# A change to a kernel

A Trainium2 kernel in Tile for eight cores. Each change is traced through the code before it is run; then its result is given, and at the end why.

## The inputs

From the reference program:

~~~python
kernel_name = 'mk_macaron_d1_jaxref_r8_39ad1c'
~~~

The reference program's inputs, by name, type and shape, before any split over the cores:

~~~text
L0_attn_x: bfloat16 [2, 1024, 128]
L0_attn_Wq: bfloat16 [128, 128]
L0_attn_Wk: bfloat16 [128, 128]
L0_attn_Wv: bfloat16 [128, 128]
L0_attn_Wb: bfloat16 [128, 4]
L0_attn_qc_w: bfloat16 [128, 4]
L0_attn_kc_w: bfloat16 [128, 4]
L0_attn_vc_w: bfloat16 [128, 4]
L0_attn_fir_s: bfloat16 [4, 32, 3]
L0_attn_fir_l: bfloat16 [4, 32, 31]
L0_attn_gW1: bfloat16 [640, 64]
L0_attn_gb1: bfloat16 [64]
L0_attn_gW2: bfloat16 [64, 4]
L0_attn_gb2: bfloat16 [4]
L0_attn_temp: bfloat16 [4]
L0_attn_eps_floor: bfloat16 [4, 4]
L0_attn_onorm_w: bfloat16 [32]
L0_attn_Wo: bfloat16 [128, 128]
L0_ffn_gate_w: bfloat16 [128, 8]
L0_ffn_gate_b: bfloat16 [8]
L0_ffn_w1: bfloat16 [8, 128, 512]
L0_ffn_b1: bfloat16 [8, 512]
L0_ffn_w2: bfloat16 [8, 512, 128]
L0_ffn_b2: bfloat16 [8, 128]
~~~

## The kernel

This version passes the check below. Parts that the changes do not touch are left out, as marked.

~~~python
import contextlib
import ml_dtypes
import numpy as np
import concourse.bass as bass
from concourse.libnrt import CoreAddress, get_dma_mask_from_physical, logical_to_physical_core_id
from concourse import mybir
from concourse.kernels.custom_comms.mesh import tile_mesh_allgather_device
A = mybir.ActivationFunctionType
O = mybir.AluOpType
X = mybir.AxisListType.X
f32 = mybir.dt.float32
bf = mybir.dt.bfloat16
GROUPS = [list(range(8))]
HALO = 33
NT = 256 + HALO
ND = 1
NM = 8 - ND
PDT = f32
def input_shard_spec():
    return {}
def _consts():
    i = np.arange(128)
    ident = np.eye(128)
    jj = i[:, None] % 32
    cc = np.arange(32)[None, :]
    c64 = np.arange(64)[None, :]
    blk = (i[:, None] % 64) // 32 == c64 // 32
# ... lines 28 to 33 left out
    for k in range(384):
        br, kind = k // 96, (k % 96) // 32
        if kind == 0:
            mean[k, br] = 1.0 / 32
        else:
            ind[k, br, kind - 1, :] = 1.0
    ind = ind.reshape(3, 128, 32).transpose(1, 0, 2).reshape(128, 96)
# ... lines 41 to 47 left out
    for e in range(8):
        ee[e, e, :] = 1.0
    p0 = 1.0 * (jj == cc)
    cb = np.concatenate([ident, mmask, amask, p0, headm, ind, mean, sm], 1)
    ce = np.concatenate([ee[:8].reshape(8, 1024), np.tile(np.arange(8)[:, None] / 16.0, (1, 128))], 1)
    cr = np.concatenate([i[:64, None] == i[None, :] % 32, i[:64, None] == i[None, :] % 64], 1)
    cf = np.concatenate([ident, np.tile(np.arange(8)[None] / 16.0, (128, 1))], 1)
# ... lines 55 to 61 left out
def kernel(tc, ins, outs):
# ... lines 63 to 65 left out
    V, S, G, PE, SP = nc.vector, nc.scalar, nc.gpsimd, nc.tensor, nc.sync
# ... lines 67 to 73 left out
    with st:
# ... lines 75 to 77 left out
        def T(shape, dt, name):
            return sb.tile(shape, dt, name=name)
        def PS(name, dt=f32, tag="b", bufs=None):
            bufs = bufs or (3 if tag in "bh" else 2)
            return ps.tile([128, 512 if dt == f32 else 1024], dt, name=name, tag=tag, bufs=bufs)
        def after(i):
            return tc.issue_after(i.ins)
        NCB = cb_np.shape[1]
        NCF = cf_np.shape[1]
# ... lines 87 to 100 left out
        def ldw1(eng, e0, e1):
            eng.dma_start(out=w1[:, e0:e1, :], in_=W1[e0:e1].rearrange("e d h -> d e h"))
        def ldw2(eng, e0, e1):
            eng.dma_start(out=w2[:, e0:e1].rearrange("p e c d -> p e (c d)"), in_=W2[e0:e1].rearrange("e (p c) d -> p e (c d)", c=4))
        pid = SP.partition_id()
        vpid = V.partition_id()
        S.dma_start(out=cf[:], in_=cfd[:, :])
        S.dma_start(out=gwb[:], in_=ins["L0_ffn_gate_w"][:, :])
        S.dma_start(out=b1z[:8, :], in_=ins["L0_ffn_b1"][:, :])
        ldw1(S, 0, 2)
        S.dma_start(out=gbb[:], in_=ins["L0_ffn_gate_b"][:].unsqueeze(0))
        xin = T([128, 3, 128], bf, "xin")
        V.memset(xin[:, 2, :], 0.0)
        SP.dma_start(out=xin[:, 0:2, :], in_=x[bass.ds(pid * 256, 256), :].rearrange("(p n) d -> p n d", p=128))
        SP.dma_start(out=xin[:HALO, 2, :], in_=x[bass.ds(((pid + 7) % 8) * 256 + 223, HALO), :])
        cw = T([128, 3, 4], bf, "cw")
        wqkv = T([128, 3, 128], bf, "wqkv")
        for k, n in enumerate("qkv"):
            SP.dma_start(out=cw[:, k, :], in_=ins["L0_attn_" + n + "c_w"][:, :])
        ldw1(SP, 2, 4)
        for k, n in enumerate("qkv"):
            SP.dma_start(out=wqkv[:, k, :], in_=ins["L0_attn_W" + n][:, :])
        ee = T([128, 9, 128], bf, "ee")
        G.memset(ee[:], 0.0)
        SP.dma_start(out=ee[:8].rearrange("p a b -> p (a b)"), in_=ced[:, :])
        SP.dma_start(out=b2[:8, :], in_=ins["L0_ffn_b2"][:, :])
        ldw1(SP, 4, 8)
        ldw2(SP, 0, 4)
        ldw2(SP, 4, 8)
        cr = T([64, 256], bf, "cr")
        SP.dma_start(out=cb[:], in_=cbd[:, :])
        core = T([128, 8], f32, "core")
        SP.dma_start(out=core[:], in_=cored[bass.ds(pid, 1), :, :].rearrange("o p k -> p (o k)"))
        off = [0]
        def cut(n, rows=128):
            ap = cb[:rows, off[0] : off[0] + n]
            off[0] += n
            return ap
# ... lines 139 to 154 left out
        wb = T([128, 4], bf, "wb")
        SP.dma_start(out=fw[:, 0:3], in_=ins["L0_attn_fir_s"][:, :, :].rearrange("h d k -> (h d) k"))
        SP.dma_start(out=fw[:, 3:34], in_=ins["L0_attn_fir_l"][:, :, :].rearrange("h d k -> (h d) k"))
        gw1x = T([128, 64], bf, "gw1x")
        gw1s = T([128, 3, 64], bf, "gw1s")
        gw1b = T([32, 4, 64], bf, "gw1b")
        gW1 = ins["L0_attn_gW1"]
        SP.dma_start(out=gw1s[:], in_=gW1[128:512, :].rearrange("(n p) k -> p n k", p=128))
        SP.dma_start(out=gw1b[:], in_=gW1[512:640, :].rearrange("(r d) k -> d r k", d=32))
        SP.dma_start(out=gw2s[:], in_=ins["L0_attn_gW2"][:, :])
        SP.dma_start(out=cr[:], in_=crd[:, :])
        SP.dma_start(out=rowb[:, 0:64], in_=ins["L0_attn_gb1"][:].unsqueeze(0))
        SP.dma_start(out=rowb[:, 64:68], in_=ins["L0_attn_gb2"][:].unsqueeze(0))
        SP.dma_start(out=rowb[:, 68:72], in_=ins["L0_attn_temp"][:].unsqueeze(0))
        SP.dma_start(out=rowb[:, 72:88], in_=ins["L0_attn_eps_floor"][:, :].rearrange("h r -> (h r)").unsqueeze(0))
        SP.dma_start(out=rowb[:, 88:120], in_=ins["L0_attn_onorm_w"][:].unsqueeze(0))
        SP.dma_start(out=gw1x[:], in_=gW1[0:128, :])
        SP.dma_start(out=wb[:], in_=ins["L0_attn_Wb"][:, :])
        wo = T([128, 128], bf, "wo")
        SP.dma_start(out=wo[:], in_=ins["L0_attn_Wo"][:, :])
        eps5 = T([128, 1], f32, "eps5")
        V.memset(eps5[:], 1e-5)
# ... lines 177 to 190 left out
        def dum(n, N=512, tag="b"):
            pwm = PS("pwm", tag=tag)
            for _ in range(n):
                i = PE.matmul(pwm[:, 0:N], lhsT=hot[:, 0:128], rhs=hot[:, 0:N], start=True, stop=True)
            return i
# ... lines 196 to 233 left out
        def ffn(nm, xt, nt, acc, fin=None, mid=None):
            C_ = [0, 128, 256][:nt]
            N = 256 + (HALO if nt == 3 else 0)
            M = 128 * nt
            f1 = nt == 3
            B8 = [128, nt, 8]
            ptr = PS(nm + "ptr", bf if f1 else f32, tag="g")
            xf = T([128, M], f32, nm + "xf")
            pl = PS(nm + "pl", tag="g")
# ... lines 243 to 246 left out
            def tr(t):
                PE.transpose(ptr[:, C_[t] : C_[t] + 128], xt[:, t, :], identb[:] if f1 else identf)
            def gate(t):
                PE.matmul(pl[:, 8 * t : 8 * t + 8], lhsT=xf[:, C_[t] : C_[t] + 128], rhs=gw[:], start=True, stop=True)
            def norm(t):
                V.tensor_scalar(xq[:, t, :], xt[:, t, :], mv[:, t, 0:1], rs[:, t : t + 1], op0=O.subtract, op1=O.mult)
                P = min(128, N - C_[t])
                PE.transpose(ptq[:, C_[t] : C_[t] + P], xq[:P, t, :], identb[:P, :P])
            def logit(t):
                V.scalar_tensor_tensor(lg[:, t, :], pl[:, 8 * t : 8 * t + 8], rs[:, t : t + 1], gb[:], op0=O.mult, op1=O.add)
# ... lines 257 to 259 left out
            if f1:
# ... lines 261 to 298 left out
                dum(3)
            else:
                mv, rs = layernorm(nm, [(xt[:, t, :], 128) for t in range(nt)], nt)
                with after(lnp[-1]):
# ... lines 303 to 327 left out
            for c in range(4):
                if c == 3:
                    if f1:
                        dum(2, tag="h")
                        folds1(0)
                        folds1(1)
                    else:
                        dum(3, 256, tag="h")
                    for t in range(nt):
# ... lines 337 to 350 left out
            def mask(e):
                V.scalar_tensor_tensor(xm[:, e, :], pmk[:, :N], (ND + e) / 16.0, xb[:], op0=O.is_equal, op1=O.mult)
            for e in range(2):
                mask(e)
            for c in range(4):
                p1m.append(PS(nm + "p1m", tag="b" if c < 3 else "h"))
                PE.matmul(p1m[c][:, :N], lhsT=b1c[:, c, :], rhs=selT[:, :N], start=True, stop=False)
            den = T(B8, f32, nm + "den")
# ... lines 359 to 399 left out
            def accum(p2s, ts, e0, e1):
                for e in range(e0, e1):
                    for p2, t in zip(p2s, ts):
                        ap = p2[:, 128 * (e - e0) : 128 * (e - e0) + 128]
                        if t == 1 and e in ((1, 2, 3) if f1 else (1, 2, 3, 4)):
                            yh = sb.tile([128, 128], f32, name=nm + "yh", tag="yh", bufs=4)
# ... lines 406 to 408 left out
                            side.append(yh)
                        else:
                            dst = fin if fin is not None and e == 7 else acc
                            V.scalar_tensor_tensor(dst[:, t, :], ap, wg[:, t, e : e + 1], acc[:, t, :], op0=O.mult, op1=O.add)
            pb2 = PS(nm + "pb2", tag="g")
            p2 = PS(nm + "p2", tag="h")
# ... lines 415 to 421 left out
            for k, (a, b) in enumerate(((1, 3), (3, 5), (5, 7), (7, 8))):
                tags = (["h", "g"], ["b"] * 2, ["h"] * 2, ["b"] * 2)[k]
                q = [PS(nm + "p2", tag=tags[t]) for t in range(2)]
                tt = (1, 0) if k == 2 and not f1 else (0, 1)
                for c, t in [(c, t) for c in range(4) for t in range(2)] if k == 0 else [(c, t) for t in tt for c in range(4)]:
                    PE.matmul(q[t][:, 0 : 128 * (b - a)], lhsT=h[:, c, C_[t] : C_[t] + 128], rhs=w2[:, a:b, c, :], start=c == 0, stop=c == 3)
                if k == 2 and f1:
# ... lines 429 to 472 left out
        def folds0():
            for k in range(3):
                G.tensor_tensor(dg[:, 4 * k : 4 * k + 4], identb[:].unsqueeze(1).broadcast_to([128, 4, 128]), cw[:, k, :].unsqueeze(2).broadcast_to([128, 4, 128]), op=O.mult)
        cwx = T([128, 3, 512], bf, "cwx")
        def folds1(k):
            pk = PS("pfold", tag="h")
            PE.matmul(pk[:], lhsT=ones, rhs=dg[:, 4 * k : 4 * k + 4, :].rearrange("p a b -> p (a b)"), start=True, stop=True)
            S.activation(cwx[:, k, :], pk[:], A.Copy)
            G.tensor_tensor(wf[:, :, k, :], cwx[:, k, :].rearrange("p (a b) -> p a b", a=4), wqkv[:, k, :].unsqueeze(1).broadcast_to([128, 4, 128]), op=O.mult)
        def foldfd(a, b):
            G.tensor_tensor(fd[:, a:b], identb[:].unsqueeze(1).broadcast_to([128, b - a, 128]), fw[:, a:b].unsqueeze(2).broadcast_to([128, b - a, 128]), op=O.mult)
        wse = T([32, 64], bf, "wse")
        wde = T([4, 2, 64], bf, "wde")
        def folds2r():
            G.tensor_copy(rowd[:, 0, :].rearrange("p (a b) -> p a b", a=2), rowb[:, 0:64].unsqueeze(1).broadcast_to([1, 2, 64]))
            G.tensor_copy(rowd[:, 1, :].rearrange("p (a b) -> p a b", a=4), rowb[:, 88:120].unsqueeze(1).broadcast_to([1, 4, 32]))
            G.tensor_copy(gw1d[:], gw1x[:].unsqueeze(1).broadcast_to([128, 2, 64]))
# ... lines 490 to 508 left out
        def folds2a():
            pst, pso = pss_
            S.activation(wse[:], pst[:32, 256:320], A.Copy)
            S.activation(wde[:].rearrange("p a b -> p (a b)"), pst[:4, 320:448], A.Copy)
            S.activation(wbm[:], pst[:, 0:256].rearrange("p (a b) -> p a b", a=4), A.Copy)
            S.activation(sm4[:, 0:30], pso[:, 0:30], A.Copy)
        def folds2e():
            V.tensor_scalar(rt[:], sm4[:, 4:8], 0.2, 10.0, op0=O.max, op1=O.min)
            V.reciprocal(rt[:], rt[:])
            G.tensor_tensor(wbd[:, 3], wbm[:, 3:4, :].broadcast_to([128, 4, 64]), headm.unsqueeze(2).broadcast_to([128, 4, 64]), op=O.mult)
# ... lines 519 to 533 left out
        def mid0():
            folds0()
        def mid2():
            folds2r()
            foldfd(8, 17)
            foldfd(17, 26)
            foldfd(26, 34)
        def mid1():
            foldfd(0, 8)
        with tc.manual_schedule(engines={mybir.EngineType.PE, mybir.EngineType.Pool, mybir.EngineType.DVE}):
# ... lines 544 to 550 left out
            xnb = T([128, 3, 128], bf, "xnb")
            pa = PS("pa", bf)
            pah = PS("pah", bf)
            xT = T([128, NT], bf, "xT")
            for t in range(2):
                V.tensor_scalar(xnb[:, t, :], x1[:, t, :], mv[:, t, 0:1], rs[:, t : t + 1], op0=O.subtract, op1=O.mult)
                PE.transpose(pa[:, 128 * t : 128 * t + 128], xnb[:, t, :], ident)
            V.tensor_scalar(xnb[:HALO, 2, :], xh, mv[:HALO, 2, 0:1], rs[:HALO, 2:3], op0=O.subtract, op1=O.mult)
            PE.transpose(pah[:, 0:HALO], xnb[:HALO, 2, :], ident[:HALO, :HALO])
            dum(1)
            V.tensor_copy(xT[:, HALO:].rearrange("c (p n) -> c n p", n=2), pa[:, 0:256].rearrange("c (n p) -> c n p", n=2))
            V.tensor_scalar(xT[:, 0:HALO], pah[:, 0:HALO], core[:, 0:1], None, op0=O.mult)
            folds2e()
        def hold(ap):
            pwm = PS("pwm")
            n = ap.shape[-1]
            PE.matmul(pwm[:, 0:n], lhsT=identf, rhs=ap, start=True, stop=True)
        def zero(p, n):
            PE.matmul(p[:, 0:n], lhsT=warm[:, 0:128], rhs=warm[:, 0:n], start=True, stop=False, skip_group_check=True)
        def hb(ap):
            return ap.unsqueeze(2).broadcast_to([128, 4, 32])
        def hv(ap):
            return ap.rearrange("p (h d) -> p h d", h=4)
        def hv2(ap):
            return ap.rearrange("p t (h d) -> p t h d", h=4)
        def hb2(ap):
            return ap.unsqueeze(3).broadcast_to([128, 2, 4, 32])
        H4 = [slice(32 * h, 32 * h + 32) for h in range(4)]
        DG = [(r, (r + k) % 4) for k in range(4) for r in range(4)]
        with tc.manual_schedule(engines={mybir.EngineType.PE, mybir.EngineType.DVE, mybir.EngineType.Activation, mybir.EngineType.Pool}):
            NV = NT - 3
# ... lines 582 to 612 left out
            def fir(n):
                for j in range(taps[0], min(34, taps[0] + n)):
                    if j < 3:
                        PE.matmul(pf[:, 0:256], lhsT=fd[:, j, :], rhs=vT[:, 28 + j : 284 + j], start=j == 0, stop=j == 2)
                    else:
                        PE.matmul(pf[:, 256:512], lhsT=fd[:, j, :], rhs=vT[:, j - 3 : j + 253], start=j == 3, stop=j == 33)
                taps[0] = min(34, taps[0] + n)
# ... lines 620 to 646 left out
            for q, src in enumerate((kn, kb)):
# ... lines 648 to 650 left out
                if not q:
                    S.activation(kkT[:, q].rearrange("p b c -> p (b c)"), pk[:, 0:256], A.Copy)
                else:
                    V.tensor_copy(kkT[:, q].rearrange("p b c -> p (b c)"), pk[:, 0:256])
            fir(3)
            def xpand(E, dst, src):
                E.tensor_tensor(dst, src.unsqueeze(2).broadcast_to([128, 4, 4, 32]), headm.unsqueeze(1).unsqueeze(3).broadcast_to([128, 4, 4, 32]), op=O.mult)
            stt = T([128, 2, 4, 2, 4], f32, "stt")
            G.memset(stt[:], 1.0)
# ... lines 660 to 666 left out
            for h in range(4):
# ... lines 668 to 678 left out
                if h == 0:
                    zc = T([128, 2, 2, 64], bf, "zc")
                    S.activation(zc[:], pgv, A.Copy)
                    G.tensor_tensor(z0[:, :, :, h, :], zc[:], mm, op=O.mult)
                else:
                    V.tensor_tensor(z0[:, :, :, h, :], pgv, mm, op=O.mult)
            for t in range(2):
# ... lines 686 to 696 left out
            def gatmm(h):
                pgat[h] = PS("pgat", tag="b" if h else "h")
                for t in range(2):
                    PE.matmul(pgat[h][:, 128 * t : 128 * t + 128], lhsT=kkT[H4[h], 0, t, :], rhs=qT[H4[h], t, :], start=True, stop=True, tile_position=(32 * h, 0))
            def gat(h):
                pav = pgat[h][:, 0:256].rearrange("p (t d) -> p t d", t=2)
                V.tensor_tensor(amx[:, :, h, :], pav, amask.unsqueeze(1).broadcast_to([128, 2, 128]), op=O.mult)
# ... lines 704 to 708 left out
            for k in range(5):
                if k < 4:
                    for t in range(2):
# ... lines 712 to 714 left out
                        pmv = pm[:, 0:512].rearrange("p (a h d) -> p a h d", a=2, h=4)
                        for a in range(2 if k < 3 else 1):
                            for h in range(4):
                                for r in range(2):
# ... lines 719 to 721 left out
                        elif t == 0:
                            V.tensor_copy(zn[:], pmv)
                        else:
                            S.activation(zn[:], pmv, A.Copy)
                for t in range(2):
# ... lines 727 to 730 left out
                    if t == 0 and k == 4:
                        V.tensor_copy(yb[t][k + 1][:], pyv[t])
                    else:
                        S.activation(yb[t][k + 1][:], pyv[t], A.Copy)
                if k < 4:
# ... lines 736 to 748 left out
            for t in range(2):
# ... lines 750 to 752 left out
                if t == 0:
                    V.tensor_scalar(an[t][:].rearrange("p a b -> p (a b)"), pA[:, 0:128], -1.0, None, op0=O.mult)
                else:
                    al = S.activation(an[t][:].rearrange("p a b -> p (a b)"), pA[:, 0:128], A.Copy, scale=-1.0)
            pw_ = PS("pw_")
# ... lines 758 to 784 left out
            def red(t, k):
                src = (bsq, br)[k][:, t, 0:2, :].rearrange("p r (h d) -> p r h d", h=4)
                V.tensor_reduce(stt[:, t, 0:2, k, :], src, axis=X, op=(O.add, O.max)[k])
# ... lines 788 to 791 left out
                PE.matmul(pSv[:, t, 0:32], lhsT=ident, rhs=p0, start=False, stop=False, skip_group_check=True)
            for r in range(4):
                for t in range(2):
                    for h in range(4):
                        PE.matmul(pSv[H4[h], t, 32:64], lhsT=knx[:, t, h, r, :], rhs=uw[t][:, h, 0, :], start=False, stop=False, skip_group_check=True)
                for t in range(2):
                    for h in range(4):
                        if r == 0:
                            PE.matmul(pSv[H4[h], t, 0:32], lhsT=an[t][H4[h], r, :], rhs=p0[H4[h], :], start=False, stop=False, tile_position=(32 * h, 32 * h), skip_group_check=True)
                        else:
                            PE.matmul(pSv[H4[h], t, :], lhsT=an[t][H4[h], r, :], rhs=sk[r][H4[h], t, :], start=False, stop=r == 3, tile_position=(32 * h, 32 * h), skip_group_check=True)
                V.tensor_copy(sk[r + 1][:], pSv)
                n = 2 if r < 3 else 1
                G.tensor_tensor(sbd[r + 1][:, 0:n], sk[r + 1][:, 0:n, 32:64].unsqueeze(2).broadcast_to([128, n, 4, 32]), headm.unsqueeze(1).unsqueeze(3).broadcast_to([128, n, 4, 32]), op=O.mult)
                fill(r)
                if r == 0:
                    for t in range(2):
                        for k in range(2):
                            PE.transpose(pbr[:, 256 * t + 128 * k : 256 * t + 128 * k + 128], brT[:, k, 128 * t : 128 * t + 128], ident)
                    S.activation(br[:, :, 0:2, :], pbr[:, 0:512].rearrange("p (t k c) -> p t k c", t=2, k=2), A.Copy)
                    S.activation(bsq[:, :, 0:2, :], br[:, :, 0:2, :], A.Square)
                if r == 1:
                    V.tensor_tensor(qh[:].rearrange("p a b -> p (a b)"), qT[:].rearrange("p a b -> p (a b)"), pw_[:, 0:256], op=O.subtract)
                if r == 2:
                    red(0, 1)
            s4 = sk[4]
            p1T = T([128, 32], bf, "p1T")
            V.transpose(p1T[:], s4[:, 1, 0:32])
            pmsg = PS("pmsg")
            zero(pmsg, 64)
            PE.matmul(pmsg[:, 32:64], lhsT=ident, rhs=s4[:, 1, 32:64], start=False, stop=False, skip_group_check=True)
            for h in range(4):
                PE.matmul(pmsg[H4[h], 0:32], lhsT=s4[H4[h], 0, 0:32], rhs=p1T[H4[h], :], start=False, stop=True, tile_position=(32 * h, 32 * h), skip_group_check=True)
                PE.matmul(pmsg[H4[h], 32:64], lhsT=p1T[H4[h], :], rhs=s4[H4[h], 0, 32:64], start=False, stop=True, tile_position=(32 * h, 32 * h), skip_group_check=True)
            mine = T([128, 64], bf, "mine")
            V.tensor_copy(mine[:], pmsg[:, 0:64])
            red(1, 1)
            red(0, 0)
            red(1, 0)
            V.tensor_scalar(stt[:, :, :, 0, :], stt[:, :, :, 0, :], 1.0 / 32, 1e-8, op0=O.mult, op1=O.max)
            tile_mesh_allgather_device(tc, ev[:, 3:11, :], mine[:], "R P F -> S P R F", replica_groups=GROUPS)
            prt = PS("prt")
            prv = prt[:, 0:256].rearrange("p (t c) -> p t c", t=2)
            for t in (1, 0):
                PE.matmul(prv[:, t, 0:32], lhsT=ident, rhs=qh[:, t, 0:32], start=True, stop=True)
            for t in (1, 0):
                for r in range(1, 4):
                    for h in range(4):
                        PE.matmul(prv[H4[h], t, H4[r]], lhsT=sk[r][H4[h], t, 0:32], rhs=qh[H4[h], t, H4[r]], start=True, stop=True, tile_position=(32 * h, 32 * h))
            rT = T([128, 2, 128], bf, "rT")
            r1b = T([128, 128], bf, "r1b")
            S.activation(r1b[:], prv[:, 1, :], A.Copy)
            S.activation(rT[:, 0, :], prv[:, 0, :], A.Copy)
            for t in range(2):
                for r in range(1, 4):
                    PE.matmul(ptk[H4[r], t, :], lhsT=qh[:, t, H4[r]], rhs=sbd[r][:, t].rearrange("p a b -> p (a b)"), start=False, stop=False, skip_group_check=True)
            for t in range(2):
                for r in range(1, 4):
                    PE.matmul(pot_[:, t, H4[r]], lhsT=sbd[r][:, t].rearrange("p a b -> p (a b)"), rhs=qh[:, t, H4[r]], start=False, stop=False, skip_group_check=True)
            s4q = sbd[4][:, 0].rearrange("p a b -> p (a b)")
            PE.matmul(pot_[:, 1, :], lhsT=s4q, rhs=r1b[:], start=False, stop=False, skip_group_check=True)
            PE.matmul(ptk[:, 1, :], lhsT=r1b[:], rhs=s4q, start=False, stop=False, skip_group_check=True)
            pr1 = PS("pr1")
            for h in range(4):
                PE.matmul(pr1[H4[h], 0:128], lhsT=s4[H4[h], 0, 0:32], rhs=r1b[H4[h], :], start=True, stop=True, tile_position=(32 * h, 32 * h))
            S.activation(rT[:, 1, :], pr1[:, 0:128], A.Copy)
            S.activation(stt[:, :, :, 0, :], stt[:, :, :, 0, :], A.Sqrt)
            for r, hf in ((0, 0), (0, 1), (1, 0)):
                PE.matmul(pg_[hf], lhsT=wbd[:, r, 2 * hf : 2 * hf + 2, :].rearrange("p a b -> p (a b)"), rhs=brT[:, r, :], start=False, stop=False, skip_group_check=True)
            pss = PS("pss")
            for t in range(2):
                PE.transpose(pss[:32, 128 * t : 128 * t + 128], stt[:, t].rearrange("p a b c -> p (a b c)"), identf)
            PE.matmul(pg_[1], lhsT=wbd[:, 1, 2:4, :].rearrange("p a b -> p (a b)"), rhs=brT[:, 1, :], start=False, stop=False, skip_group_check=True)
            stT = T([32, 256], bf, "stT")
            S.activation(stT[:], pss[:32, 0:256], A.Copy)
            def wstm(hf):
                PE.matmul(pg_[hf], lhsT=wst[:, 2 * hf : 2 * hf + 2, :].rearrange("p a b -> p (a b)"), rhs=stT[:], start=False, stop=False, skip_group_check=True)
            em = T([128, 3, 64], bf, "em")
            V.tensor_tensor(em[:], ev[:, bass.ds(vpid, 3), :], core[:, 1:4].unsqueeze(2).broadcast_to([128, 3, 64]), op=O.mult)
            sj = em[:, 0, 32:64]
            for j in range(2):
                px = PS("px")
                PE.matmul(px[:, 0:32], lhsT=ident, rhs=em[:, j + 1, 32:64], start=True, stop=False, skip_group_check=True)
                for h in range(4):
                    PE.matmul(px[H4[h], 0:32], lhsT=em[H4[h], j + 1, 0:32], rhs=sj[H4[h]], start=False, stop=True, tile_position=(32 * h, 32 * h), skip_group_check=True)
                if j == 0:
                    sn = T([128, 32], bf, "sin0")
                    V.tensor_copy(sn[:], px[:, 0:32])
                    sj = sn[:]
                wstm(j)
            sbd_in = T([128, 4, 32], bf, "sbd_in")
            V.tensor_tensor(sbd_in[:], px[:, 0:32].unsqueeze(1).broadcast_to([128, 4, 32]), headm.unsqueeze(2).broadcast_to([128, 4, 32]), op=O.mult)
            sinb = sbd_in[:].rearrange("p a b -> p (a b)")
            PE.matmul(po[:, 0:256], lhsT=sinb, rhs=rT[:].rearrange("p a b -> p (a b)"), start=False, stop=True, skip_group_check=True)
            for t in range(2):
                PE.matmul(ptk[:, t, :], lhsT=rT[:, t, :], rhs=sinb, start=False, stop=True, skip_group_check=True)
            sqT = T([128, 256], bf, "sqT")
            i = S.activation(sqT[:], po[:, 0:256], A.Square)
            S.activation(brT[:, 2, :], po[:, 0:256], A.Copy)
            mxd = T([128, 2, 4], f32, "mxd")
            V.tensor_reduce(mxd[:], hv2(ptk), axis=X, op=O.max)
            psd = PS("psd")
            PE.matmul(psd[:4, 0:256], lhsT=headm, rhs=sqT[:], start=True, stop=True)
            sdr = T([4, 256], f32, "sdr")
            i = S.activation(sdr[:], psd[:4, 0:256], A.Sqrt, scale=1.0 / 32)
            S.preload_act_table(A.Gelu)
            pmx = PS("pmx")
            for t in range(2):
                PE.transpose(pmx[:4, 128 * t : 128 * t + 128], mxd[:, t, :], identf)
            V.tensor_scalar(sdm[:4, :], sdr[:], 1e-4, None, op0=O.max)
            V.tensor_copy(sdm[32:36, :], pmx[:4, 0:256])
            for hf in range(2):
                PE.matmul(pg_[hf], lhsT=wbd[:, 2, 2 * hf : 2 * hf + 2, :].rearrange("p a b -> p (a b)"), rhs=brT[:, 2, :], start=False, stop=False, skip_group_check=True)
            for hf in range(2):
                PE.matmul(pg_[hf], lhsT=wsd[:, 2 * hf : 2 * hf + 2, :].rearrange("p a b -> p (a b)"), rhs=sdm[:], start=False, stop=True, skip_group_check=True)
            hm = T([128, 2, 256], bf, "hm")
            for hf in range(2):
                S.activation(hm[:, hf, :], pg_[hf], A.Gelu, bias=gb1)
            S.activation(br[:, :, 2, :], ptk, A.Copy)
            plg = PS("plg")
            PE.matmul(plg[:, 0:32], lhsT=onesf[:], rhs=b2t[0:1].rearrange("p a b -> p (a b)").unsqueeze(1).broadcast_to([1, 2, 16]), start=True, stop=False, skip_group_check=True)
            for t in range(2):
                for hf in range(2):
                    PE.matmul(plg[:, 16 * t + 8 * hf : 16 * t + 8 * hf + 8], lhsT=hm[:, hf, 128 * t : 128 * t + 128], rhs=gw2bd[:, hf].rearrange("p a b -> p (a b)"), start=False, stop=True, skip_group_check=True)
            dum(6)
            l = T([128, 8, 4], f32, "l")
            lp = plg[:, 0:32].rearrange("p (h r) -> p h r", r=4)
            mx = T([128, 8], f32, "mx")
            def b4(ap):
                return ap.unsqueeze(2).broadcast_to([128, 8, 4])
            V.tensor_reduce(mx[:], lp, axis=X, op=O.max)
            V.tensor_tensor(l[:], lp, b4(mx[:]), op=O.subtract)
            th = T([128, 8, 4], f32, "th")
            i = S.activation(th[:], l[:], A.Tanh, scale=0.5)
            S.preload_act_table(A.Sqrt)
            den = T([128, 8, 4], f32, "den")
            V.tensor_scalar(den[:], th[:], -1.0, 1.0, op0=O.mult, op1=O.add)
            V.reciprocal(den[:], den[:])
            ex = T([128, 8, 4], f32, "ex")
            V.scalar_tensor_tensor(ex[:], th[:], 1.0, den[:], op0=O.add, op1=O.mult)
            sx = T([128, 8], f32, "sx")
            V.tensor_reduce(sx[:], ex[:], axis=X, op=O.add)
            hold(sx[:])
            dum(4)
            fs = T([128, 8, 4], f32, "fs")
            V.tensor_tensor(fs[:].rearrange("p (t h) r -> p t h r", t=2), flr[:].rearrange("p (a b) -> p a b", a=4).unsqueeze(1).broadcast_to([128, 2, 4, 4]), sx[:].rearrange("p (t h) -> p t h", t=2).unsqueeze(3).broadcast_to([128, 2, 4, 4]), op=O.mult)
            V.tensor_tensor(ex[:], ex[:], fs[:], op=O.max)
            ws = T([128, 8], f32, "ws")
            we = T([128, 8], f32, "we")
            om = T([128, 2, 4, 128], f32, "om")
            oo = T([128, 2, 128], f32, "oo")
            ot = T([128, 2, 2, 128], f32, "ot")
            o2 = T([128, 2, 128], f32, "o2")
            os_ = T([128, 2, 4], f32, "os")
            onn = T([128, 2, 128], bf, "onn")
            pot = PS("pot", bf)
            oT = T([128, 256], bf, "oT")
            pat = PS("pat")
            x2 = T([128, 2, 128], f32, "x2")
            def wmul(E, t, r0, r1):
                n = r1 - r0
                wv = ex[:, 4 * t : 4 * t + 4, r0:r1].rearrange("p h r -> p r h").unsqueeze(3).broadcast_to([128, n, 4, 32])
                E.tensor_tensor(om[:, t, r0:r1, :].rearrange("p r (h d) -> p r h d", h=4), br[:, t, r0:r1, :].rearrange("p r (h d) -> p r h d", h=4), wv, op=O.mult)
            wmul(G, 1, 0, 2)
            wmul(V, 0, 0, 4)
            wmul(V, 1, 2, 4)
            V.tensor_tensor(ot[:, 0], om[:, 0, 0:2, :], om[:, 0, 2:4, :], op=O.add)
            G.tensor_tensor(ot[:, 1, 0, :], om[:, 1, 0, :], om[:, 1, 1, :], op=O.add)
            V.tensor_tensor(ot[:, 1, 1, :], om[:, 1, 2, :], om[:, 1, 3, :], op=O.add)
            V.tensor_tensor(oo[:, 0, :], ot[:, 0, 0, :], ot[:, 0, 1, :], op=O.add)
            V.tensor_tensor(oo[:, 1, :], ot[:, 1, 0, :], ot[:, 1, 1, :], op=O.add)
            V.tensor_reduce(ws[:], ex[:], axis=X, op=O.add)
            V.scalar_tensor_tensor(we[:], ws[:], 1e-5, ws[:], op0=O.mult, op1=O.mult)
            hold(oo[:, 0, 0:8])
            dum(4)
            for t in range(2):
                S.activation(o2[:, t, :], oo[:, t, :], A.Square)
                V.tensor_reduce(os_[:, t, :], hv(o2[:, t, :]), axis=X, op=O.add)
            V.scalar_tensor_tensor(os_[:].rearrange("p a b -> p (a b)"), os_[:].rearrange("p a b -> p (a b)"), 1.0 / 32, we[:], op0=O.mult, op1=O.add)
            S.activation(os_[:], os_[:], A.Sqrt)
            hold(os_[:].rearrange("p a b -> p (a b)"))
            dum(2, 256)
            osr = T([128, 2, 4], f32, "osr")
            V.reciprocal(osr[:], os_[:])
            for t in range(2):
                V.tensor_tensor(hv(onn[:, t, :]), hv(oo[:, t, :]), hb(osr[:, t, :]), op=O.mult)
                PE.transpose(pot[:, 128 * t : 128 * t + 128], onn[:, t, :], ident)
            dum(2, 256)
            V.tensor_copy(oT[:], pot[:, 0:256])
            for n in range(2):
                PE.matmul(pat[:, 128 * n : 128 * n + 128], lhsT=oT[:].rearrange("c (p n) -> c n p", n=2)[:, n, :], rhs=wop[:], start=True, stop=True)
            dum(3, 256)
            for n in range(2):
                V.tensor_tensor(x2[:, n, :], pat[:, 128 * n : 128 * n + 128], x1[:, n, :], op=O.add)
        x3 = T([128, 2, 128], f32, "x3")
        fin = T([128, 2, 128], bf, "fin")
        with tc.manual_schedule(engines={mybir.EngineType.PE, mybir.EngineType.DVE}):
            ffn("f2", x2, 2, x3, fin)
        fing = T([128, 8, 256], bf, "fing")
        G.memset(fing[:], 0.0)
        fsrc = fin[:].rearrange("p a b -> p (a b)")
        with tc.collective(replica_groups=GROUPS, shared_outs=[fing[:]], sems=1) as cc:
            (recv,) = cc.sems
            for arm in tc.SwitchCoreId([mybir.EngineType.Pool], n=128):
                rank = arm.logical % 8
                base = arm.logical - rank
                dst = logical_to_physical_core_id(base)
                to = CoreAddress.from_physical(dst)
                cc.remote_dma(fing[:, rank, :], fsrc, remote_sem=recv, pid=to.pnc, routing_id=to.rid, dma_engine_mask=get_dma_mask_from_physical(arm.pa.phys, dst))
                if rank == 0:
                    inc = sum(get_dma_mask_from_physical(logical_to_physical_core_id(base + r), dst).bit_count() for r in range(8))
                    cc.wait_inc(recv, inc, acquire=[fing[:]])
        ov = out.rearrange("(r p n) d -> p r (n d)", r=8, p=128)
        for k in range(4):
            (SP if k % 2 else S).dma_start(out=ov[:, 2 * k : 2 * k + 2, :], in_=fing[:, 2 * k : 2 * k + 2, :])
~~~

## The check

Each version is built for the chip and then run in the instruction-level simulator with its race detector on. The run must end, and the outputs must be finite and agree with the reference within bounds. A version can fail by a data race, a semaphore race, a deadlock, NaN or inf, wrong values, a read of memory that it has not written, or a refusal by the build. The simulator fills memory that was never written with NaN and refuses most reads of bytes that still belong to an earlier tile. Tile gives a tile its slot at its first write; tiles of one tag take their slots in the order in which the code first writes them, while other ready work may be reordered; a deadlock over slots is found when the kernel is built.

## Change 1, to the kernel above

~~~diff
--- before.py
+++ after.py
@@ -989,7 +989,9 @@
             ffn("f2", x2, 2, x3, fin)
         fing = T([128, 8, 256], bf, "fing")
         G.memset(fing[:], 0.0)
+        ov = out.rearrange("(r p n) d -> p r (n d)", r=8, p=128)
         fsrc = fin[:].rearrange("p a b -> p (a b)")
+        SP.dma_start(out=ov[:, 0, :], in_=fsrc)
         with tc.collective(replica_groups=GROUPS, shared_outs=[fing[:]], sems=1) as cc:
             (recv,) = cc.sems
             for arm in tc.SwitchCoreId([mybir.EngineType.Pool], n=128):
@@ -997,10 +999,11 @@
                 base = arm.logical - rank
                 dst = logical_to_physical_core_id(base)
                 to = CoreAddress.from_physical(dst)
-                cc.remote_dma(fing[:, rank, :], fsrc, remote_sem=recv, pid=to.pnc, routing_id=to.rid, dma_engine_mask=get_dma_mask_from_physical(arm.pa.phys, dst))
-                if rank == 0:
-                    inc = sum(get_dma_mask_from_physical(logical_to_physical_core_id(base + r), dst).bit_count() for r in range(8))
+                if rank:
+                    cc.remote_dma(fing[:, rank, :], fsrc, remote_sem=recv, pid=to.pnc, routing_id=to.rid, dma_engine_mask=get_dma_mask_from_physical(arm.pa.phys, dst))
+                else:
+                    inc = sum(get_dma_mask_from_physical(logical_to_physical_core_id(base + r), dst).bit_count() for r in range(1, 8))
+                    cc.wait_entry_barrier(synchronizes=[fing[:]])
                     cc.wait_inc(recv, inc, acquire=[fing[:]])
-        ov = out.rearrange("(r p n) d -> p r (n d)", r=8, p=128)
-        for k in range(4):
-            (SP if k % 2 else S).dma_start(out=ov[:, 2 * k : 2 * k + 2, :], in_=fing[:, 2 * k : 2 * k + 2, :])
+        for E, a, b in ((SP, 1, 4), (S, 4, 8)):
+            E.dma_start(out=ov[:, a:b, :], in_=fing[:, a:b, :])
~~~

### Trace

1. The diff, in order.
   - `ov = out.rearrange(...)` moves above the collective. It is a view only.
   - A new `SP.dma_start(out=ov[:, 0, :], in_=fsrc)` runs on every core. It reads SBUF `fin` and writes block r=0 of that core's DRAM `out`.
   - In the switch, rank 0 no longer issues `cc.remote_dma`. Ranks 1..7 still do, to `fing[:, rank, :]` on the base core with semaphore `recv`.
   - For rank 0, `inc` sums over `range(1, 8)`, and `cc.wait_entry_barrier(synchronizes=[fing[:]])` is added before `cc.wait_inc`.
   - Four output DMAs of two blocks become two: SP takes blocks 1..3 and S takes blocks 4..7.
   - No PSUM bank, pool tag or tile shape changes.

2. The new SP DMA: are its operands legal? `fin` is `T([128, 2, 128], bf, "fin")`, so `fsrc` is [128, 256] bf16. `ov` maps row `(r p n)` and column `d` to `p r (n d)`. With r=8, p=128 and n=2 that is 2048 rows, and `ov[:, 0, :]` is [128, 256]. The shapes agree. The old stores copied bf16 `fing` into the same `out` from SP and S, so no cast appears here that was not there before. The Trainium skill (DMA: Bandwidth & Descriptors) limits casts to GpSimd queues; source dtype bf16 is unchanged, so that limit is met as before. Both sides are SBUF or DRAM. Legal.

3. Who writes `fin` before this DMA reads it? `ffn("f2", x2, 2, x3, fin)` passes `fin` as the destination, and `accum` has `dst = fin if fin is not None and e == 7 else acc`. For e=7, t=0 and t=1, the vector instruction writes `dst[:, t, :]`. The side branch takes only t=1 and e in 1..4, so e=7 is always in the `else`. Both halves, 2 x 128 columns, are therefore written when `accum` reaches e=7; the last group in the loop is `(7, 8)`. The call for it is in omitted lines, but the old remote sends read the same whole `fsrc`. The read is a tracked tile access, so the DMA waits for both vector writes. No unwritten read follows.

4. Can the SP DMA collide with the remote send on ranks 1..7? Both only read `fin`, and nothing printed writes `fin` afterwards. These two reads do not race.

5. Is block r=0 of `out` written twice, or left out? Previously k=0 wrote blocks 0 and 1 from `fing[:, 0:2, :]`. Now the SP DMA writes block 0, `(SP, 1, 4)` writes 1, 2, 3, and `(S, 4, 8)` writes 4, 5, 6, 7. The counts are 1 + 3 + 4 = 8 blocks, disjoint. The shapes are [128, 3, 256] and [128, 4, 256] on each side. The SBUF side has partitions only in dim 0; later dims step inside a row of 8 x 256 elements. No overlap on DRAM means the two SP DMAs need no order between them.

6. Are the values of block 0 the right ones on the base core? In the old kernel rank 0 sent `fsrc` to `fing[:, 0, :]` on itself and then stored it to block 0. Now the same bytes go straight to block 0. On ranks 1..7, block 0 now receives their own `fin` where it formerly received zeros from `G.memset(fing[:], 0.0)`. Could that spoil the result? In the old version those cores received nothing, since every send targets `base`; their `out` was all zeros and could not have matched a full reference. The full result was therefore on rank 0, and the changed bytes elsewhere are finite.

7. The semaphore count. Take base 0. Senders are ranks 1, 2, ..., 7, each with mask `get_dma_mask_from_physical(arm.pa.phys, dst)`. Rank 0 sums the bit counts of `logical_to_physical_core_id(base + r)` for r=1 through r=7 with the same `dst`. First trip r=1 matches arm 1, r=4 matches arm 4, r=7 matches arm 7. The self term r=0 has gone from both sides. If each mask has m_r bits, increments total m_1 + ... + m_7 and the wait is for exactly that. No short count that would hang, and no early pass: the threshold needs every sender's full share.

8. Does a remote write still land after rank 0's `memset` of `fing`? The old rank 0 arm had a `remote_dma`, an instruction with which the collective could order entry. With it gone, rank 0 would have only a wait. The new `cc.wait_entry_barrier(synchronizes=[fing[:]])` stands in its place, naming the shared buffer. The senders' own `remote_dma` lines are unchanged, with the same `shared_outs=[fing[:]]`, so their condition for starting is as before: the receiver's readiness, which covers the memset that was traced earlier than the collective. The inner workings of that barrier are not printed.

9. Could the barrier on rank 0 hang? It would wait on peers entering the collective. Ranks 1..7 enter through the same `with tc.collective` and do not wait for data from rank 0 inside it, since only rank 0 calls `wait_inc`. Rank 0 announces entry before the switch arm's wait, or the old senders could never have started. No cycle is visible. The new SP DMA sits on another queue and depends only on `fin`.

10. Are the final loads ordered after the arrivals? `cc.wait_inc(recv, inc, acquire=[fing[:]])` names the whole buffer, so SP's read of blocks 1..3 and S's read of 4..7 follow it by a tracked dependency. On ranks 1..7 they read the memset zeros. `fing[:, 0, :]` is no longer read by any store. The Trainium skill (DMA: Bandwidth & Descriptors) says the full increment means the data has landed, and step 7 shows the full sum is awaited.

11. X-bar transposes beside remote writes are a known hang, but the printed transposes are PE or vector ones, and no DMA transpose appears. The DMA descriptor counts are a few hundred, far below 65,535 per engine.

12. Weighing: no certain fault was found. The riskiest access is peers' writes into rank 0's `fing` after the self-send's removal; on entry the senders' condition for starting is as before, the receiver's readiness, and on exit it is closed by `acquire=[fing[:]]` with the matching seven-sender sum. The remaining doubt is the barrier's use in a single arm, a semaphore matter or a build refusal. The forecast is a pass.

Verdict before the run: it passes the check (chance of passing: 83 in 100).

### Result

The version passed the check.

## Why change 1 passed

A near version deadlocked:

~~~text
concourse.bass_interp.DeadlockException: Deadlock detected!
 Core 0 deadlocked waiting for Sem102 (collective_1_88), sem=80 is_ge 96 in instruction I-3791
 Core 0 deadlocked waiting for Sem97 (barrier_Pool_Activation_PE_DVE_SP_release), sem=0 is_ge 1 in instruction I-3394
~~~

From that version to this one:

~~~diff
--- before.py
+++ after.py
@@ -1003,5 +1003,5 @@
                     cc.remote_dma(fing[:, rank, :], fsrc, remote_sem=recv, pid=to.pnc, routing_id=to.rid, dma_engine_mask=get_dma_mask_from_physical(arm.pa.phys, dst))
                 else:
-                    inc = sum(get_dma_mask_from_physical(logical_to_physical_core_id(base + r), dst).bit_count() for r in range(8))
+                    inc = sum(get_dma_mask_from_physical(logical_to_physical_core_id(base + r), dst).bit_count() for r in range(1, 8))
                     cc.wait_entry_barrier(synchronizes=[fing[:]])
                     cc.wait_inc(recv, inc, acquire=[fing[:]])
~~~

On the base core, the output DMAs may read `fing` only after the seven peers have pushed their blocks. The easiest place to break this is the announced count, because the change removes rank 0's own send.

`if rank:` now guards `cc.remote_dma`, so nothing on rank 0 adds to `recv`. The matching line is `for r in range(1, 8)`, which leaves rank 0's mask out of `inc`.

The near version kept `range(8)` with the send already gone. Its message shows `sem=80 is_ge 96`: the peers delivered 80 and the missing 16 is rank 0's own share. The corrected sum is therefore 96 - 16 = 80, which is what arrives.

`cc.wait_inc` itself executes nothing by default. The wait belongs to later accesses of `fing` or to the end of the kernel, so I-3791 is likely one of these; the message does not say which. The second line, Sem97 at 0, is likely an engine held at a barrier behind it.

In the kernel before the change the same `range(8)` was sound because rank 0 also sent. That an announced count must not exceed what the senders deliver follows from the code and the message; a smaller count, which neither run tries, would let the output DMAs start before every block had landed. The new block 0 store reads `fin` after `accum` has written it, and the blocks 0, 1..3 and 4..7 do not overlap. The simulator pass settles nothing about the chip.

The trace in hindsight. Step 7 decided it: the self term left both sides, and the near run gives its numbers, 80 delivered against 96 asked.

Step 8 is false in "rank 0 would have only a wait", and step 9 in "the switch arm's wait": `cc.wait_inc` by default only declares a count, executes nothing and holds no engine in the arm. Later accesses of `fing` carry the wait. The conclusion of step 8 survives.

Steps 8, 9 and 12 also rested on how the entry barrier works inside, which is not printed. The result settles that its use in one arm builds and neither hangs nor races in the simulator. Step 3 relied on a call to `accum` in left-out lines.

To carry over. When a core stops sending to itself in a collective, check that its own mask bits also leave the sum passed to `cc.wait_inc`, so the announced count equals what the remaining senders deliver.
